# Batched image-text embedding, multi-head attention and a gated mixture of experts

A Trainium2 kernel in raw Bass, and a series of changes to it. Each change is traced through the code, then its result is given.

A start-up block loads the weights, turns some of them on TensorE through the four banks of `work`, and splits many of them into high and low parts. The main block runs the segments `pro`, `first`, a device loop over the middle items, `last` and `epi`, each of 108 steps, so that one item's attention overlaps the previous item's feed-forward and the next item's embedding. `plan` places small units of work at steps, and each unit takes the next `work` bank in turn. `filled` and `drained` count the fills and drains of each bank, and further semaphores order probabilities, sums, normalisation and the DMAs of SyncE. Before `run`, every engine waits for the start-up memsets through `prepared`.

## The inputs

The reference program's inputs, by name, type and shape:

~~~text
x: float32 [16, 32, 32, 29]
x_txt: int32 [16, 77]
L0_tok_W: float32 [29, 128]
L0_txt_pos_table: float32 [512, 128]
L0_txt_nest_table: float32 [16, 128]
L0_txt_seg_table: float32 [8, 128]
L0_txt_W: float32 [384, 128]
L0_attn_kernel: float32 [24, 128, 64]
L0_attn_head_kernel: float32 [512, 128]
L0_ffn_ln_scale: float32 [128]
L0_ffn_ln_bias: float32 [128]
L0_ffn_shared_in_w: float32 [512, 128]
L0_ffn_shared_out_w: float32 [128, 256]
L0_ffn_shared_out_b: float32 [128]
L0_ffn_expert_in_w: float32 [512, 128]
L0_ffn_expert_out_weight: float32 [8, 128, 256]
L0_ffn_expert_out_bias: float32 [8, 128]
L0_ffn_group_gate_w: float32 [2, 128]
L0_ffn_expert_gate_w: float32 [8, 128]
L0_ffn_group_bias: float32 [2]
L0_ffn_expert_bias: float32 [8]
~~~

## The kernel

This version passes the check below. Parts that the changes do not touch are left out, as marked.

~~~python
from contextlib import ExitStack
import numpy as np
import concourse.bass as bass
from concourse import mybir
from concourse.alu_op_type import AluOpType as ALU
F32 = mybir.dt.float32
F32R = mybir.dt.float32r
I32 = mybir.dt.int32
ACT = mybir.ActivationFunctionType
AX = mybir.AxisListType
P = 128
B, HW, F = 16, 1024, 29
TXT = 77
T = HW + TXT
TP = T + 1
IMG = HW // P
NT = IMG + 1
TW = NT * P
D = 128
H, DH = 8, 64
PAIRS = H // 2
CHUNK = 368
CHUNKS = [(0, CHUNK), (CHUNK, CHUNK), (2 * CHUNK, TP - 2 * CHUNK)]
NC = len(CHUNKS)
STEPS = NC * NT
ALL = PAIRS * STEPS
GW = 3 * P
E, EG, HID = 8, 4, 256
KC = HID // P
HALF = H * DH // 2
EPS = 1e-5
NEST, SEG = 16, 8
LANES = 4
SB = 3
NP = 3
PROJ = [4 + j for j in range(NT)]
STATS, TURN, GATE, WEIGHTS = 13, 18, 22, 25
EMBED = 60
MAXROW = 23
STORE = 102
PAUSE = ("pause",)
DIV = 4
def rows(t):
    return P if t < IMG else TXT
def queries(j):
    return P if j < IMG else TP - IMG * P
LOAD = {"v": (48, 0, 36), "qk": (48, 95, 130), "max": (16, 50, 0), "maxrow": (10, 50, 0), "sum": (65, 0, 36),
        "proj": (88, 20, 0), "turn1": (30, 50, 50), "turn2": (30, 0, 50), "gate": (60, 180, 0),
        "count": (30, 0, 50), "up": (48, 60, 20), "upx": (48, 60, 36), "shared": (66, 20, 0),
        "expert": (135, 155, 0), "turnx": (20, 0, 40), "embed": (90, 70, 0)}
STEP = (130, 0, 70)
EVEN_MAX, EVEN_V, EVEN_POST = (0, 1, 0), (1, 0, 0), (1, 0.5, 0)
def projections(p):
    return [("qk", p, "kq"[n % 2], n // 2) for n in range(2 * NC)]
def maxima(p):
    units, first_need, seen = [], {}, set()
    for n in range(1, 2 * NC):
        c0, cw = CHUNKS[(n - 1) // 2]
        new = [("max", p, i, j, c) for i in range(2) for j in range(NT) for c in range(n // 2 + 1)
               if j * P + queries(j) <= c0 + cw and (i, j, c) not in seen]
        seen |= {u[2:] for u in new}
        first_need[new[0]] = projections(p)[0 if n == 1 else n:n + 1]
        units += new
    return units, first_need
def load(u):
    return LOAD["upx" if u[0] == "up" and u[2:] == (1, u[3], 1) else u[0]]
def plan(attn, post, prep):
    at = [[] for _ in range(ALL)]
    used = [list(STEP) if attn else [0, 0, 0] for _ in range(ALL)]
    def put(s, u):
        at[s].append(u)
        used[s] = [a + b for a, b in zip(used[s], load(u))]
        if u[0] == "sum":
            for part in range(DIV + 1):
                used[s + 1 + part][1] += 63 if part < DIV else 45
        if load(u) == LOAD["upx"]:
            used[s + 2][1] += 50
    def fill(units, first, last, weights):
        def weighted(loads):
            return sum(w * x for w, x in zip(weights, loads))
        def place(level):
            s, backlog, places = first, 0, []
            for u in units:
                while s <= last and (u == PAUSE or weighted(used[s]) + backlog >= level):
                    backlog = max(0, backlog + weighted(used[s]) - level)
                    s += 1
                    if u == PAUSE:
                        break
                if s > last:
                    return None
                if u != PAUSE:
                    places.append((s, u))
                    backlog += weighted(load(u))
            return places
        level = 50
        while place(level) is None:
            level += 2
        for s, u in place(level):
            put(s, u)
    if attn:
        for q in range(PAIRS * NC - 1):
            put(NT * (q + 1) + 2, ("sum", q))
# ... lines 103 to 119 left out
            used[EMBED + 2 + g][1] += 90
        used[EMBED + 4][1] += 130
        for g in range(3):
            put(EMBED + 11 + g, ("turn1", g))
    for p in range(PAIRS):
        if (attn and p < PAIRS - 1) or (prep and p == PAIRS - 1):
            nxt = (p + 1) % PAIRS
            for n, u in enumerate(projections(nxt)):
                put(STEPS * p + n, u)
            fill(maxima(nxt)[0], STEPS * p + 3, STEPS * p + MAXROW - 1, EVEN_MAX)
            put(STEPS * p + MAXROW, ("maxrow", nxt))
    if attn:
        fill([("v", 1, j) for j in range(NT)], 14, 2 * STEPS - 3, EVEN_V)
    if prep:
        fill([("v", 0, j) for j in range(NT)], EMBED + 15, ALL - 2, EVEN_V)
    if post:
        units = []
        for c in range(3):
            for path in (1, 0):
                units += [("up", c, path, k, half) for k in range(KC) for half in range(2)] + [PAUSE]
            for t in range(3 * c, 3 * c + 3):
                units += [("shared", t), ("expert", t, 0), ("expert", t, 1)]
        fill(units, WEIGHTS + 3, STORE - 2, EVEN_POST)
    return at
class Segment:
    def __init__(self, attn, post, prep, before):
        self.attn, self.post, self.prep = attn, post, prep
        self.ends = post
        self.at = plan(attn, post, prep)
        self.before = before
        self.uses = [0] * LANES
        self.bank, self.order = {}, {}
        n = 0
        for units in self.at:
            for u in units:
                k = n % LANES
                self.bank[u] = k
                self.uses[k] += 1
                self.order[u] = self.uses[k]
                n += 1
    def after(self, times):
        return [b + times * u for b, u in zip(self.before, self.uses)]
    def value(self, it, u):
        k = self.bank[u]
        return it * self.uses[k] + self.before[k] + self.order[u]
def fusion_kernel(nc, x, x_txt, tok_w, pos, nest, seg, txt_w, attn_w, head_w, ln_scale, ln_bias,
# ... lines 166 to 168 left out
    text_dram = nc.dram_tensor("text_rows", (B, TXT, D), F32, kind="Internal").ap()
    resid_dram = nc.dram_tensor("resid_rows", (B, P, NT * D), F32, kind="Internal").ap()
    def sb(stack, name, shape, dt=F32):
        return stack.enter_context(nc.sbuf_tensor(name, shape, dt))
    def sem(name):
        return ctx.enter_context(nc.semaphore(name))
    scores = ctx.enter_context(nc.psum_tensor("scores", [P, SB, 512], F32))
    o_ps = ctx.enter_context(nc.psum_tensor("o_ps", [P, 512], F32))
    work = ctx.enter_context(nc.psum_tensor("work", [P, LANES, 512], F32))
# ... lines 178 to 203 left out
    s_chain = sem("s_chain")
    with ExitStack() as tmp:
        attn_raw = sb(tmp, "attn_raw", [P, 3 * H, DH])
        in_raw = sb(tmp, "in_raw", [P, 2, 4, D])
        out_raw = sb(tmp, "out_raw", [P, 1 + E, HID])
        gates_raw = sb(tmp, "gates_raw", [2 + E, D])
        pos_raw = sb(tmp, "pos_raw", [TXT, D])
        tab_raw = sb(tmp, "tab_raw", [NEST + SEG, D])
        txt_wr = sb(tmp, "txt_wr", [P, 3, D])
        turned = sb(tmp, "turned", [P, 4, 512])
        tabs_n = sb(tmp, "tabs_n", [P, NEST + SEG])
        tabs_s = sb(tmp, "tabs_s", [P, NEST + SEG])
        pos_t = sb(tmp, "pos_t", [P, TXT])
        base = sb(tmp, "base", [TXT, D])
        rows24 = sb(tmp, "rows24", [NEST + SEG, D])
        tok_i = sb(tmp, "tok_i", [B, TXT], I32)
        tok = sb(tmp, "tok", [B, TXT])
        opens = sb(tmp, "opens", [B, TXT])
        closes = sb(tmp, "closes", [B, TXT])
# ... lines 223 to 232 left out
        N_ZEROED = 4
        @block.gpsimd
        def _(pool):
            nc.gpsimd.memset(ident[:], 0.0).then_inc(s_pool, 1)
            pool.wait_ge(s_pool, 1)
            nc.gpsimd.affine_select(out=ident[:], in_=ident[:], compare_op=ALU.not_equal, fill=1.0,
                                    base=0, pattern=[[-1, P]], channel_multiplier=1).then_inc(s_pool, 1)
            nc.gpsimd.iota(iota_e[:], pattern=[[1, NEST]], base=0, channel_multiplier=0,
                           allow_small_or_imprecise_dtypes=True).then_inc(s_pool, 1)
        @block.sync
        def _(sp):
            sp.dma_start(tok_i[:], x_txt).then_inc(loaded, 16)
            sp.dma_start(pos_raw[:], pos[0:TXT, :]).then_inc(raw_loaded, 16)
            sp.dma_start(tab_raw[0:NEST, :], nest).then_inc(raw_loaded, 16)
            sp.dma_start(tab_raw[NEST:NEST + SEG, :], seg).then_inc(raw_loaded, 16)
            sp.dma_start(txt_wr[:], txt_w.rearrange("(a p) n -> p a n", p=P)).then_inc(raw_loaded, 16)
            sp.dma_start(gates_raw[0:2, :], group_w).then_inc(raw_loaded, 16)
            sp.dma_start(gates_raw[2:2 + E, :], expert_w).then_inc(raw_loaded, 16)
            sp.dma_start(in_raw[:, 0], sh_in.rearrange("(a p) n -> p a n", p=P)).then_inc(raw_loaded, 16)
            sp.dma_start(in_raw[:, 1], ex_in.rearrange("(a p) n -> p a n", p=P)).then_inc(raw_loaded, 16)
            sp.dma_start(out_raw[:, 0], sh_out).then_inc(raw_loaded, 16)
            sp.dma_start(out_raw[:, 1:], ex_out.rearrange("e p n -> p e n")).then_inc(raw_loaded, 16)
            sp.dma_start(attn_raw[:], attn_w.rearrange("a p n -> p a n")).then_inc(raw_loaded, 16)
            sp.dma_start(wo[:], head_w.rearrange("(a p) n -> p a n", p=P)).then_inc(raw_loaded, 16)
            sp.dma_start(ln_cols[:, 0:1], ln_scale.rearrange("(p a) -> p a", a=1)).then_inc(raw_loaded, 16)
            sp.dma_start(ln_cols[:, 1:2], ln_bias.rearrange("(p a) -> p a", a=1)).then_inc(raw_loaded, 16)
            sp.dma_start(gate_b[:, 0:2], group_b.rearrange("(a n) -> a n", a=1).broadcast_to((P, 2))).then_inc(raw_loaded, 16)
            sp.dma_start(gate_b[:, 2:2 + E], expert_b.rearrange("(a n) -> a n", a=1).broadcast_to((P, E))).then_inc(raw_loaded, 16)
            sp.wait_ge(zeroed, N_ZEROED)
            for q in range(4):
                sp.dma_start(bias_rows[32 * q:32 * q + E, q, :], ex_out_b).then_inc(raw_loaded, 16)
                sp.dma_start(bias_rows[32 * q + E:32 * q + E + 1, q, :],
                             sh_out_b.rearrange("(a n) -> a n", a=1)).then_inc(raw_loaded, 16)
                sp.dma_start(tok_blocks[32 * q:32 * q + F, q, :], tok_w).then_inc(raw_loaded, 16)
            sp.wait_ge(s_taken, 11)
            sp.dma_start(text_dram.rearrange("b t d -> t b d"), text_h[:]).then_inc(s_stored, 16)
            sp.wait_ge(s_stored, 16)
            sp.wait_ge(raw_loaded, 16 * 28)
# ... lines 271 to 274 left out
        NG = len(groups)
        @block.tensor
        def _(pe):
            pe.wait_ge(raw_loaded, 16 * 28)
            pe.wait_ge(s_pool, 2)
            nc.tensor.transpose(work[:, 0, 0:2 + E], gates_raw[:], ident[0:2 + E, 0:2 + E])
            nc.tensor.transpose(work[:, 0, 16:16 + TXT], pos_raw[:], ident[0:TXT, 0:TXT])
            nc.tensor.transpose(work[:, 0, 128:128 + NEST + SEG], tab_raw[:],
                                ident[0:NEST + SEG, 0:NEST + SEG]).then_inc(s_turned, 1)
            pe.wait_ge(s_dve, 1)
            nc.tensor.transpose(work[0:TXT, 1, 0:B], idx[:, 0, :], ident[0:B, 0:B])
            nc.tensor.transpose(work[0:TXT, 1, B:2 * B], idx[:, 1, :], ident[0:B, 0:B]).then_inc(s_turned, 1)
            pe.wait_ge(s_taken, 1)
            nc.tensor.matmul(work[0:TXT, 2, 0:D], pos_t[:], txt_wr[:, 0, :], start=True, stop=True)
            nc.tensor.matmul(work[0:NEST + SEG, 2, D:2 * D], tabs_n[:], txt_wr[:, 1, :], start=True, stop=False)
            nc.tensor.matmul(work[0:NEST + SEG, 2, D:2 * D], tabs_s[:], txt_wr[:, 2, :],
                             start=False, stop=True).then_inc(s_turned, 1)
            pe.wait_ge(s_taken, 3)
            for g in range(4):
                for i in range(4):
                    last = nc.tensor.transpose(work[0:NEST + SEG, g, i * TXT:(i + 1) * TXT],
                                               onehot[:, 4 * g + i, :], ident[0:TXT, 0:TXT])
                last.then_inc(s_turned, 1)
            for g in range(4):
                pe.wait_ge(s_taken, 4 + g)
                for i in range(4):
                    last = nc.tensor.matmul(work[0:TXT, g, i * D:(i + 1) * D],
                                            hot_t[:, 4 * g + i, :], rows24[:], start=True, stop=True)
                last.then_inc(s_turned, 1)
            for g, group in enumerate(groups):
                pe.wait_ge(s_taken, 8 + g)
                for i, (src, _) in enumerate(group):
                    last = nc.tensor.transpose(work[:, g % LANES, i * P:(i + 1) * P], src, ident[:])
                last.then_inc(s_turned, 1)
        @block.scalar
        def _(act):
            act.wait_ge(raw_loaded, 16 * 28)
            v = attn_raw[:].rearrange("p (h w) n -> p w h n", w=3)
            nc.scalar.copy(wqk_hi[:, 0], v[:, 0])
            nc.scalar.copy(wqk_hi[:, 1], v[:, 1])
            nc.scalar.copy(wv_hi[:].rearrange("p (h n) -> p h n", h=H), v[:, 2]).then_inc(s_hi, 1)
        @block.vector
        def _(dve):
            nc.vector.memset(bias_rows[:], 0.0).then_inc(zeroed, 1)
            nc.vector.memset(tok_blocks[:], 0.0).then_inc(zeroed, 1)
            nc.vector.memset(ones[:], 1.0).then_inc(zeroed, 1)
            nc.vector.memset(one_b[:], 1.0).then_inc(zeroed, 1)
            done = [0]
            chain = s_chain
            def then(ins):
                done[0] += 1
                ins.then_inc(chain, 1)
                dve.wait_ge(chain, done[0])
            dve.wait_ge(loaded, 16)
# ... lines 329 to 346 left out
            nc.vector.tensor_copy(idx[:, 1, :], low[:]).then_inc(s_dve, 1)
            dve.wait_ge(s_turned, 1)
            nc.vector.tensor_copy(gate_w[:], work[:, 0, 0:2 + E])
            nc.vector.tensor_copy(pos_t[:], work[:, 0, 16:16 + TXT])
            nc.vector.memset(tabs_n[:, NEST:], 0.0)
            nc.vector.memset(tabs_s[:, 0:NEST], 0.0)
            nc.vector.tensor_copy(tabs_n[:, 0:NEST], work[:, 0, 128:128 + NEST])
            nc.vector.tensor_copy(tabs_s[:, NEST:], work[:, 0, 128 + NEST:128 + NEST + SEG]).then_inc(s_taken, 1)
            dve.wait_ge(s_turned, 2)
            then(nc.vector.tensor_copy(idx_t[:].rearrange("p a b -> p (a b)"), work[0:TXT, 1, 0:2 * B]))
            dve.wait_ge(s_pool, 3)
            for w, (a, n) in enumerate(((0, NEST), (NEST, SEG))):
                last = nc.vector.tensor_tensor(onehot[:, :, a:a + n],
                                               idx_t[:, w, :].unsqueeze(2).broadcast_to((TXT, B, n)),
                                               iota_e[:, 0:n].unsqueeze(1).broadcast_to((TXT, B, n)), ALU.is_equal)
            last.then_inc(s_taken, 1)
            dve.wait_ge(s_turned, 3)
            then(nc.vector.tensor_copy(base[:], work[0:TXT, 2, 0:D]))
            nc.vector.tensor_copy(rows24[:], work[0:NEST + SEG, 2, D:2 * D]).then_inc(s_taken, 1)
            for g in range(4):
                dve.wait_ge(s_turned, 4 + g)
                nc.vector.tensor_copy(hot_t[:, 4 * g:4 * g + 4, :].rearrange("p a b -> p (a b)"),
                                      work[0:NEST + SEG, g, 0:4 * TXT]).then_inc(s_taken, 1)
            for g in range(4):
                dve.wait_ge(s_turned, 8 + g)
                nc.vector.tensor_tensor(text_h[:, 4 * g:4 * g + 4, :],
                                        work[0:TXT, g, :].rearrange("p (a b) -> p a b", a=4),
                                        base[:].unsqueeze(1).broadcast_to((TXT, 4, D)), ALU.add).then_inc(s_taken, 1)
            for g, group in enumerate(groups):
                dve.wait_ge(s_turned, 12 + g)
                n = len(group) * P
                then(nc.vector.tensor_copy(turned[:, g % 4, 0:n], work[:, g % LANES, 0:n]))
                if g < 2:
                    then(nc.vector.tensor_copy(up_hi[:, g].rearrange("p a n -> p (a n)"), turned[:, g % 4, :]))
                    nc.vector.tensor_tensor(up_lo[:, g].rearrange("p a n -> p (a n)"), turned[:, g % 4, :],
                                            up_hi[:, g].rearrange("p a n -> p (a n)"), ALU.subtract).then_inc(s_taken, 1)
                    continue
                for i in range(len(group)):
                    m = 4 * (g - 2) + i
                    e, k = m // KC, m % KC
                    src = turned[:, g % 4, i * P:(i + 1) * P]
                    if e == 0:
                        ins = nc.vector.tensor_copy(down_sh[:, k, :], src)
                    else:
                        hi, lo = down_hi[:, k, (e - 1) * D:e * D], down_lo[:, k, (e - 1) * D:e * D]
                        then(nc.vector.tensor_copy(hi, src))
                        ins = nc.vector.tensor_tensor(lo, src, hi, ALU.subtract)
                    if i < len(group) - 1:
                        then(ins)
                ins.then_inc(s_taken, 1)
            dve.wait_ge(s_hi, 1)
            v = attn_raw[:].rearrange("p (h w) n -> p w h n", w=3)
            nc.vector.tensor_tensor(wqk_lo[:, 0], v[:, 0], wqk_hi[:, 0], ALU.subtract)
            nc.vector.tensor_tensor(wqk_lo[:, 1], v[:, 1], wqk_hi[:, 1], ALU.subtract)
            nc.vector.tensor_tensor(wv_lo[:].rearrange("p (h n) -> p h n", h=H), v[:, 2],
                                    wv_hi[:].rearrange("p (h n) -> p h n", h=H), ALU.subtract)
    yt_hi = sb(ctx, "yt_hi", [P, TW], F32R)
    yt_lo = sb(ctx, "yt_lo", [P, TW], F32R)
    q_a = [[sb(ctx, f"q_a{r}{i}", [P, TP], F32R) for i in range(2)] for r in range(2)]
    k_a = [[sb(ctx, f"k_a{r}{i}", [P, TP], F32R) for i in range(2)] for r in range(2)]
# ... lines 407 to 466 left out
    norm_ready = [sem(f"norm_ready{n}") for n in range(2)]
    flat_split = sem("flat_split")
    sel_ready = sem("sel_ready")
    sel_exp = sem("sel_exp")
    counted = sem("counted")
    tanh_ready = sem("tanh_ready")
    hid_hi_ready = sem("hid_hi_ready")
    hid_split = sem("hid_split")
    sp_passed = sem("sp_passed")
    prepared = sem("prepared")
    last_max = [maxima(p)[0][-1] for p in range(PAIRS)]
    max_needs = {}
    for p in range(PAIRS):
        max_needs.update(maxima(p)[1])
    pro = Segment(False, False, True, [0] * LANES)
    first = Segment(True, False, True, pro.after(1))
    loop = Segment(True, True, True, first.after(1))
    last = Segment(True, True, False, loop.after(B - 2))
    epi = Segment(False, True, False, last.after(1))
    def wait(eng, s, v):
        if not isinstance(v, int) or v > 0:
            eng.wait_ge(s, v)
    def wait_filled(eng, seg, it, u):
        wait(eng, filled[seg.bank[u]], seg.value(it, u))
    def wait_drained(eng, seg, it, *units):
        for k in range(LANES):
            of_bank = [u for u in units if seg.bank[u] == k]
            if of_bank:
                wait(eng, drained[k], seg.value(it, max(of_bank, key=seg.order.get)))
    def wait_bank(eng, seg, it, u, *needed):
        wait(eng, drained[seg.bank[u]], seg.value(it, u) - 1)
        wait_drained(eng, seg, it, *[n for n in needed if seg.bank[n] != seg.bank[u]])
    def run(eng, step):
        def iteration(seg, it, b):
            for s in range(ALL):
                step(seg, it, b, s)
        iteration(pro, 0, -1)
        iteration(first, 0, 0)
        with eng.Fori(1, B - 1) as b:
            iteration(loop, b - 1, b)
        iteration(last, 0, B - 1)
        iteration(epi, 0, B)
    def cut(s):
        return s // STEPS, s % STEPS // NT, s % NT
    def summed(s):
        return (NT - 1) * (s // NT) + max(s % NT, 1)
    block = ctx.enter_context(nc.Block())
    @block.tensor
    def _(pe):
# ... lines 516 to 635 left out
        def weigh(seg, it, b, s):
            p, c, t = cut(s)
            pe.wait_ge(probs_ready, 2 * (ALL * b + s + 1))
            if s == 0:
                for k in range(LANES):
                    wait(pe, drained[k], it * seg.uses[k] + seg.before[k])
            if s == ALL // 2:
                wait_drained(pe, seg, it, *[("v", 1, j) for j in range(NT)])
            if t == 0:
                wait(pe, heads_out, PAIRS * NC * b + s // NT)
            cw, n = CHUNKS[c][1], rows(t)
            for i in range(2):
                h = 2 * p + i
                mm = nc.tensor.matmul(o_ps[64 * i:64 * i + 64, 0:cw], values[0:n, t, h * DH:(h + 1) * DH],
                                      probs[0:n, s % NP, i, 0:cw], start=(t == 0), stop=(t == NT - 1))
            mm.then_inc(probs_used, 1)
# ... lines 652 to 656 left out
                weigh(seg, it, b - 1, ALL - 1)
            if seg.attn and s > 0:
                early = len(units) // 2 if s % NT else 0
                for u in units[:early]:
                    unit(seg, it, b, u)
                units = units[early:]
                weigh(seg, it, b, s - 1)
            for u in units:
                unit(seg, it, b, u)
        pe.wait_ge(prepared, 1)
        run(pe, step)
    @block.scalar
    def _(act):
        def unit(seg, it, b, u):
            k, kind = seg.bank[u], u[0]
            w = work[:, k, :]
            if kind not in ("v", "qk", "sum", "turn1", "turn2", "count", "up", "turnx") or (kind == "up" and u[4]):
                return
            wait_filled(act, seg, it, u)
            if kind == "v":
                _, half, j = u
                wait(act, probs_used, ALL * b if half else ALL * b + ALL // 2)
                nc.scalar.copy(values[:, j, half * HALF:(half + 1) * HALF], w[:, 0:HALF]).then_inc(drained[k], 1)
            elif kind == "qk":
                _, p, what, c = u
                c0, cw = CHUNKS[c]
                for i in range(2):
                    src = w[64 * i:64 * i + 64, 0:cw]
                    a, z = (k_a, k_a) if what == "k" else (q_a, q_b)
                    nc.scalar.copy(a[p % 2][i][0:64, c0:c0 + cw], src)
                    o = 64 if what == "k" else 0
                    nc.scalar.copy(z[p % 2][i][o:o + 64, c0:c0 + cw], src).then_inc(qk_hi, 1)
            elif kind == "sum":
                q = u[1]
                cw = CHUNKS[q % NC][1]
                nc.scalar.copy(sums[:, q % 2, 0, 0:cw], w[:, 0:cw]).then_inc(drained[k], 1)
            elif kind == "turn1":
                g = u[1]
                nc.scalar.copy(yt_hi[:, g * GW:(g + 1) * GW], w[:, 0:GW]).then_inc(yt_hi_ready, 1)
            elif kind == "turn2":
                g = u[1]
                nc.scalar.activation(normed[:, g * GW:(g + 1) * GW], w[:, 0:GW], ACT.Identity,
                                     bias=ln_cols[:, 1:2], scale=ln_cols[:, 0:1]).then_inc(drained[k], 1)
            elif kind == "count":
                nc.scalar.copy(counts_t[:], w[:, 0:3 * P]).then_inc(drained[k], 1)
            elif kind == "turnx":
                nc.scalar.copy(x_t, w[:, 0:2 * P]).then_inc(drained[k], 1)
            elif kind == "up":
                _, c, path, k2, half = u
                nc.scalar.activation(hid[:, path, k2, :], w[:, 0:GW], ACT.Tanh, scale=0.5).then_inc(tanh_ready, 1)
        def normalise(n, item, src, g):
            act.wait_ge(shift_ready[n], item + 1)
            for j in range(3 * g, 3 * g + 3):
                nc.scalar.activation(normed[:, j * D:(j + 1) * D], src[:, j, :], ACT.Identity,
                                     bias=shift[n][:, j:j + 1], scale=rstd[n][:, j:j + 1]).then_inc(norm_ready[n], 1)
        def heads(seg, it, b, q):
            act.wait_ge(probs_used, ALL * b + NT * (q + 1))
            if q < NC and seg.post:
                wait_filled(act, seg, it, ("proj", 3 * q + 2))
            c0, cw = CHUNKS[q % NC]
            nc.scalar.copy(heads_t[:, q // NC, c0:c0 + cw], o_ps[:, 0:cw]).then_inc(heads_out, 1)
        def step(seg, it, b, s):
            if seg.attn:
                p, c, t = cut(s)
                wait(act, probs_used, ALL * b + s - NP + 1)
                if not isinstance(b, int) or b > 0 or s >= NP:
                    wait(act, sums_done, (NT - 1) * PAIRS * NC * b + summed(s - NP))
                cw, n = CHUNKS[c][1], rows(t)
                for i in range(2):
                    h = 2 * s + i
                    act.wait_ge(scores_ready, 2 * ALL * b + h + 1)
                    nc.scalar.activation(probs[0:n, s % NP, i, 0:cw], scores[0:n, h % SB, 0:cw], ACT.Exp,
                                         scale=DH ** -0.5).then_inc(probs_ready, 1)
                if t == 0 and s > 0:
                    heads(seg, it, b, s // NT - 1)
            if s == 0 and seg.ends:
                heads(seg, it, b - 1, PAIRS * NC - 1)
            if seg.post and s == GATE + 2:
                act.wait_ge(sel_ready, b)
                nc.scalar.activation(e_exp[:], e_sel[:], ACT.Exp).then_inc(sel_exp, 1)
            for u in seg.at[s]:
                unit(seg, it, b, u)
            if seg.post and TURN - 2 <= s <= TURN:
                normalise(1, b - 1, h_out, s - TURN + 2)
            if seg.prep and EMBED + 8 <= s <= EMBED + 10:
                normalise(0, b + 1, h_in, s - EMBED - 8)
            for u in seg.at[s - 1] if s > 0 else []:
                if load(u) == LOAD["upx"]:
                    wait_drained(act, seg, it, u)
                    nc.scalar.copy(hid_hi[:, u[3], :], hid[:, 1, u[3], :]).then_inc(hid_hi_ready, 1)
        act.wait_ge(prepared, 1)
        run(act, step)
    @block.vector
    def _(dve):
        done = [0]
        inverted = {}
        def then(ins):
            done[0] += 1
            ins.then_inc(s_chain, 1)
            dve.wait_ge(s_chain, done[0])
        def unit(seg, it, b, u):
            k, kind = seg.bank[u], u[0]
            w = work[:, k, :]
# ... lines 760 to 762 left out
            if kind == "qk":
# ... lines 764 to 766 left out
                for i in range(2):
# ... lines 768 to 772 left out
                    else:
                        ins = nc.vector.tensor_tensor(q_a[p % 2][i][64:128, c0:c0 + cw], src,
                                                      q_b[p % 2][i][0:64, c0:c0 + cw], ALU.subtract)
                ins.then_inc(drained[k], 1)
            elif kind == "max":
                _, p, i, j, c = u
# ... lines 779 to 851 left out
        def split_flat(seg, it, c):
            wait_drained(dve, seg, it, ("turn2", c))
            src = normed[:, c * GW:(c + 1) * GW]
            then(nc.vector.tensor_copy(flat_hi[:], src))
            nc.vector.tensor_tensor(flat_lo[:], src, flat_hi[:], ALU.subtract).then_inc(flat_split, 1)
        def statistics(src, tiles):
            for j in tiles:
                ins = nc.vector.bn_stats(stats[:, j, :], src[:, j, :])
            return ins
        def moments(n):
            nc.vector.tensor_tensor(mean2[:], stats[:, :, 1], stats[:, :, 4], ALU.add)
            nc.vector.tensor_tensor(msq[:], stats[:, :, 2], stats[:, :, 5], ALU.add)
            then(nc.vector.tensor_tensor(mdiff[:], stats[:, :, 1], stats[:, :, 4], ALU.subtract))
            nc.vector.tensor_scalar(neg_mean[n][:], mean2[:], -0.5, None, ALU.mult)
            then(nc.vector.scalar_tensor_tensor(out=mdiff[:], in0=mdiff[:], scalar=0.25, in1=mdiff[:],
                                                op0=ALU.mult, op1=ALU.mult))
            ins = nc.vector.scalar_tensor_tensor(out=var[n][:], in0=msq[:], scalar=1.0 / D, in1=mdiff[:],
                                                 op0=ALU.mult, op1=ALU.add)
            then(ins)
            scale, eps = (1.0 + EPS, EPS * EPS) if n else (1.0, EPS)
            nc.vector.tensor_scalar(var[n][:], var[n][:], scale, eps, ALU.mult, ALU.add).then_inc(var_ready[n], 1)
        def choose_group():
            nc.vector.tensor_tensor(g_on[:, 0, :], logits[:, :, 0], logits[:, :, 1], ALU.is_ge)
            then(nc.vector.tensor_tensor(g_on[:, 1, :], logits[:, :, 1], logits[:, :, 0], ALU.is_gt))
            for g, o in ((0, e_tmp), (1, e_sel)):
                ins = nc.vector.tensor_tensor(o[:], logits[:, :, 2 + g * EG:2 + (g + 1) * EG],
                                              g_on[:, g, :].unsqueeze(2).broadcast_to((P, NT, EG)), ALU.mult)
            then(ins)
            then(nc.vector.tensor_tensor(e_sel[:], e_sel[:], e_tmp[:], ALU.add))
            then(nc.vector.tensor_reduce(e_max[:], e_sel[:], AX.X, ALU.max))
        def rank_experts():
            for d in (1, 2, 3):
                nc.vector.tensor_tensor(beats[:, d - 1, :, 0:EG - d], e_sel[:, :, d:], e_sel[:, :, 0:EG - d], ALU.is_gt)
            then(nc.vector.tensor_copy(rank[:], four[:].unsqueeze(1).broadcast_to((P, NT, EG))))
            nc.vector.tensor_tensor(e_sel[:], e_sel[:], e_max[:].unsqueeze(2).broadcast_to((P, NT, EG)),
                                    ALU.subtract).then_inc(sel_ready, 1)
            for d in (1, 2, 3):
                m = beats[:, d - 1, :, 0:EG - d]
                then(nc.vector.tensor_tensor(rank[:, :, 0:EG - d], rank[:, :, 0:EG - d], m, ALU.add))
                then(nc.vector.tensor_tensor(rank[:, :, d:], rank[:, :, d:], m, ALU.subtract))
            then(nc.vector.tensor_scalar(rank[:], rank[:], 1.5, None, ALU.is_lt))
        def weights(b):
            for g in range(2):
                nc.vector.tensor_tensor(counts[:, 0:NT, g * EG:(g + 1) * EG], rank[:],
                                        g_on[:, g, :].unsqueeze(2).broadcast_to((P, NT, EG)), ALU.mult)
            nc.vector.memset(counts[:, 0:NT, E:E + 1], 1.0).then_inc(counted, 1)
            dve.wait_ge(sel_exp, b)
            nc.vector.tensor_tensor(e_tmp[:], e_exp[:], rank[:], ALU.mult)
# ... lines 900 to 906 left out
            for g in range(2):
                ins = nc.vector.tensor_tensor(comb[:, :, g * EG:(g + 1) * EG], e_tmp[:],
                                              g_on[:, g, :].unsqueeze(2).broadcast_to((P, NT, EG)), ALU.mult)
            then(ins)
        def step(seg, it, b, s):
            if s == 0:
                if done[0]:
                    nc.vector.sem_clear(s_chain)
                done[0] = 0
            for u in seg.at[s - 2] if s > 1 else []:
                if load(u) == LOAD["upx"]:
                    _, c, _, k2, _ = u
                    dve.wait_ge(hid_hi_ready, 3 * KC * (b - 1) + KC * c + k2 + 1)
                    nc.vector.tensor_tensor(hid_lo[:, k2, :], hid[:, 1, k2, :], hid_hi[:, k2, :],
                                            ALU.subtract).then_inc(hid_split, 1)
            for u in seg.at[s]:
                unit(seg, it, b, u)
            for part in range(DIV + 1):
                for u in seg.at[s - 1 - part] if s > part else []:
                    if u[0] == "sum":
                        divide(seg, it, b, u[1], part)
            if seg.post:
                for g in range(3):
                    if s == PROJ[3 * g + 2] + 1:
                        wait_drained(dve, seg, it, *[("proj", j) for j in range(3 * g, 3 * g + 3)])
                        then(statistics(h_out, range(3 * g, 3 * g + 3)))
# ... lines 933 to 939 left out
                    weights(b)
            if seg.prep:
                for g in range(2):
                    if s == EMBED + 2 + g:
                        wait_drained(dve, seg, it, ("embed", g))
                        then(statistics(h_in, range(4 * g, 4 * g + 4 + g)))
                if s == EMBED + 4:
                    moments(0)
        nc.vector.sem_clear(s_chain)
        for r in range(2):
            for i in range(2):
                nc.vector.memset(q_b[r][i][64:128, :].bitcast(F32), 0.0)
                then(nc.vector.memset(k_b[r][i][64:128, :].bitcast(F32), 0.0))
                nc.vector.memset(k_b[r][i][64:65, :].bitcast(F32), 1.0)
        nc.vector.memset(heads_t[:], 0.0)
        nc.vector.memset(part_max[:], 0.0)
        nc.vector.memset(h_in[:], 0.0)
        nc.vector.memset(minus_half[:], -0.5)
        nc.vector.memset(four[:, 0:1], 0.0)
        nc.vector.memset(four[:, 1:2], 1.0)
        nc.vector.memset(four[:, 2:3], 2.0)
        nc.vector.memset(four[:, 3:4], 3.0)
        nc.vector.memset(counts[:], 0.0).then_inc(prepared, 1)
        dve.wait_ge(prepared, 1)
        run(dve, step)
    @block.gpsimd
    def _(pool):
        def root(n, item):
            pool.wait_ge(var_ready[n], item + 1)
            nc.gpsimd.tensor_tensor(rstd[n][:], var[n][:], minus_half[:], ALU.pow).then_inc(rstd_ready[n], 1)
            pool.wait_ge(rstd_ready[n], item + 1)
            nc.gpsimd.tensor_tensor(shift[n][:], neg_mean[n][:], rstd[n][:], ALU.mult).then_inc(shift_ready[n], 1)
        def step(seg, it, b, s):
            if seg.post and s == STATS:
                root(1, b - 1)
            if seg.prep and s == EMBED + 4:
                root(0, b + 1)
            if not seg.attn:
                return
            p, c, t = cut(s)
            if t == 0:
                return
            q = s // NT
            cw, n = CHUNKS[c][1], rows(t)
            pool.wait_ge(probs_ready, 2 * (ALL * b + s + 1))
            acc = sums[0:n, q % 2, :, 0:cw]
            if t == 1:
                if not isinstance(b, int) or b > 0 or q >= 2:
                    pool.wait_ge(heads_scaled, PAIRS * NC * b + q - 1)
                nc.gpsimd.tensor_tensor(acc, probs[:, (s - 1) % NP, :, 0:cw], probs[:, s % NP, :, 0:cw],
                                        ALU.add).then_inc(sums_done, 1)
            else:
                pool.wait_ge(sums_done, (NT - 1) * (PAIRS * NC * b + q) + t - 1)
                nc.gpsimd.tensor_tensor(acc, acc, probs[0:n, s % NP, :, 0:cw], ALU.add).then_inc(sums_done, 1)
        pool.wait_ge(prepared, 1)
        run(pool, step)
    @block.sync
    def _(sp):
        def wait_then(sem_wait, *args):
            sem_wait(*args)
            sp.sem_inc(sp_passed, 1)
        x_rows = x.rearrange("b h w f -> b (h w) f").rearrange("b (p j) f -> b p j f", j=IMG)
        out_img = out[:, 0:HW, :].rearrange("b (p j) d -> b p j d", j=IMG)
        def seed(n):
            sp.dma_start(h_in[:, 0:IMG, :], pe_table.rearrange("(p j) d -> p j d", j=IMG)).then_inc(seeded, 16)
            sp.dma_start(h_in[0:TXT, IMG, :], text_dram[n]).then_inc(seeded, 16)
        def step(seg, it, b, s):
            if seg.post and s == 0:
                wait_then(sp.wait_ge, resid_stored, 16 * b)
                sp.dma_start(h_out[:].rearrange("p a n -> p (a n)"), resid_dram[b - 1]).then_inc(resid_loaded, 16)
            if seg.prep and s == 30:
                if seg.post:
                    wait_then(wait_drained, sp, seg, it, ("count",))
                sp.dma_start(counts[:, 0:IMG, 0:F], x_rows[b + 1]).then_inc(x_loaded, 16)
                wait_then(wait, sp, norm_ready[0], NT * (b + 1))
                seed(b + 1)
            if seg.prep and s == EMBED + 3:
                wait_then(wait_drained, sp, seg, it, ("embed", 1))
                sp.dma_start(resid_dram[b + 1], h_in[:].rearrange("p a n -> p (a n)")).then_inc(resid_stored, 16)
                wait_then(sp.wait_ge, resid_stored, 16 * (b + 2))
            for u in seg.at[s]:
                if u[0] == "maxrow":
                    wait_then(wait_drained, sp, seg, it, u)
                    for i in range(2):
                        row = q_b[u[1] % 2][i][64:65, :].bitcast(F32)
                        r = i * NT
                        sp.dma_start(row[:, 0:HW].rearrange("p (a n) -> p a n", a=IMG),
                                     max_rows[r:r + IMG, :].bitcast(F32)).then_inc(max_loaded, 16)
                        sp.dma_start(row[:, HW:TP], max_rows[r + IMG:r + NT, 0:TP - HW].bitcast(F32)).then_inc(max_loaded, 16)
            if seg.post and s == STORE:
                wait_then(wait_drained, sp, seg, it, ("expert", NT - 1, 1))
                sp.dma_start(out_img[b - 1], h_out[:, 0:IMG, :]).then_inc(out_stored, 16)
                sp.dma_start(out[b - 1, HW:T, :], h_out[0:TXT, IMG, :]).then_inc(out_stored, 16)
                wait_then(sp.wait_ge, out_stored, 32 * b)
        sp.wait_ge(prepared, 1)
        run(sp, step)
    ctx.close()
_INS = ['x', 'x_txt', 'L0_tok_W', 'L0_txt_pos_table', 'L0_txt_nest_table', 'L0_txt_seg_table', 'L0_txt_W',
        'L0_attn_kernel', 'L0_attn_head_kernel', 'L0_ffn_ln_scale', 'L0_ffn_ln_bias', 'L0_ffn_shared_in_w',
        'L0_ffn_shared_out_w', 'L0_ffn_shared_out_b', 'L0_ffn_expert_in_w', 'L0_ffn_expert_out_weight',
        'L0_ffn_expert_out_bias', 'L0_ffn_group_gate_w', 'L0_ffn_expert_gate_w', 'L0_ffn_group_bias',
        'L0_ffn_expert_bias']
def position_table():
    position = np.arange(HW, dtype=np.float32)[:, None]
    div_term = np.exp(np.arange(0, D, 2, dtype=np.float32) * np.float32(-np.log(10000.0) / D))
    table = np.zeros((HW, D), dtype=np.float32)
    table[:, 0::2] = np.sin(position * div_term)
    table[:, 1::2] = np.cos(position * div_term)
    return table
def kernel(**inputs):
# ... lines 1050 to 1053 left out
    for name in _INS + ["pe_table"]:
        a = np.ascontiguousarray(inputs[name] if name in inputs else position_table())
        arrays[f"in_{name}_dram"] = a
        args.append(nc.dram_tensor(f"in_{name}_dram", a.shape, mybir.dt.from_np(a.dtype), kind="ExternalInput").ap())
    args.append(nc.dram_tensor("out_0_dram", (B, T, D), F32, kind="ExternalOutput").ap())
# ... lines 1059 to 1062 left out
~~~

## The check

Each version is built for the chip and then run in the instruction-level simulator with its race detector on. The run must end, and the outputs must be finite and agree with the reference within bounds. A version can fail by a data race (a PSUM bank conflict among them), a semaphore race, a deadlock, NaN or inf, wrong values, a read of memory that it has not written, or a refusal by the build. The simulator fills memory that was never written with NaN and refuses most reads of bytes that still belong to an earlier tile.

## Change 1, to the kernel above

~~~diff
--- before.py
+++ after.py
@@ -210,7 +210,6 @@
         pos_raw = sb(tmp, "pos_raw", [TXT, D])
         tab_raw = sb(tmp, "tab_raw", [NEST + SEG, D])
         txt_wr = sb(tmp, "txt_wr", [P, 3, D])
-        turned = sb(tmp, "turned", [P, 4, 512])
         tabs_n = sb(tmp, "tabs_n", [P, NEST + SEG])
         tabs_s = sb(tmp, "tabs_s", [P, NEST + SEG])
         pos_t = sb(tmp, "pos_t", [P, TXT])
@@ -313,6 +312,18 @@
             nc.scalar.copy(wqk_hi[:, 0], v[:, 0])
             nc.scalar.copy(wqk_hi[:, 1], v[:, 1])
             nc.scalar.copy(wv_hi[:].rearrange("p (h n) -> p h n", h=H), v[:, 2]).then_inc(s_hi, 1)
+            for g, group in enumerate(groups):
+                act.wait_ge(s_turned, 12 + g)
+                w = work[:, g % LANES, :]
+                if g < 2:
+                    nc.scalar.copy(up_hi[:, g].rearrange("p a n -> p (a n)"), w).then_inc(s_hi, 1)
+                    continue
+                for i in range(len(group)):
+                    m = 4 * (g - 2) + i
+                    e, k = m // KC, m % KC
+                    dst = down_sh[:, k, :] if e == 0 else down_hi[:, k, (e - 1) * D:e * D]
+                    ins = nc.scalar.copy(dst, w[:, i * P:(i + 1) * P])
+                ins.then_inc(s_hi, 1)
         @block.vector
         def _(dve):
             nc.vector.memset(bias_rows[:], 0.0).then_inc(zeroed, 1)
@@ -373,28 +384,20 @@
                                         work[0:TXT, g, :].rearrange("p (a b) -> p a b", a=4),
                                         base[:].unsqueeze(1).broadcast_to((TXT, 4, D)), ALU.add).then_inc(s_taken, 1)
             for g, group in enumerate(groups):
-                dve.wait_ge(s_turned, 12 + g)
-                n = len(group) * P
-                then(nc.vector.tensor_copy(turned[:, g % 4, 0:n], work[:, g % LANES, 0:n]))
+                dve.wait_ge(s_hi, 2 + g)
+                w = work[:, g % LANES, :]
                 if g < 2:
-                    then(nc.vector.tensor_copy(up_hi[:, g].rearrange("p a n -> p (a n)"), turned[:, g % 4, :]))
-                    nc.vector.tensor_tensor(up_lo[:, g].rearrange("p a n -> p (a n)"), turned[:, g % 4, :],
+                    nc.vector.tensor_tensor(up_lo[:, g].rearrange("p a n -> p (a n)"), w,
                                             up_hi[:, g].rearrange("p a n -> p (a n)"), ALU.subtract).then_inc(s_taken, 1)
                     continue
                 for i in range(len(group)):
                     m = 4 * (g - 2) + i
                     e, k = m // KC, m % KC
-                    src = turned[:, g % 4, i * P:(i + 1) * P]
-                    if e == 0:
-                        ins = nc.vector.tensor_copy(down_sh[:, k, :], src)
-                    else:
-                        hi, lo = down_hi[:, k, (e - 1) * D:e * D], down_lo[:, k, (e - 1) * D:e * D]
-                        then(nc.vector.tensor_copy(hi, src))
-                        ins = nc.vector.tensor_tensor(lo, src, hi, ALU.subtract)
-                    if i < len(group) - 1:
-                        then(ins)
+                    if e > 0:
+                        cols = slice((e - 1) * D, e * D)
+                        ins = nc.vector.tensor_tensor(down_lo[:, k, cols], w[:, i * P:(i + 1) * P],
+                                                      down_hi[:, k, cols], ALU.subtract)
                 ins.then_inc(s_taken, 1)
-            dve.wait_ge(s_hi, 1)
             v = attn_raw[:].rearrange("p (h w) n -> p w h n", w=3)
             nc.vector.tensor_tensor(wqk_lo[:, 0], v[:, 0], wqk_hi[:, 0], ALU.subtract)
             nc.vector.tensor_tensor(wqk_lo[:, 1], v[:, 1], wqk_hi[:, 1], ALU.subtract)
@@ -473,7 +476,9 @@
     hid_hi_ready = sem("hid_hi_ready")
     hid_split = sem("hid_split")
     sp_passed = sem("sp_passed")
+    cleared = sem("cleared")
     prepared = sem("prepared")
+    PREPARED = 2
     last_max = [maxima(p)[0][-1] for p in range(PAIRS)]
     max_needs = {}
     for p in range(PAIRS):
@@ -663,7 +668,7 @@
                 weigh(seg, it, b, s - 1)
             for u in units:
                 unit(seg, it, b, u)
-        pe.wait_ge(prepared, 1)
+        pe.wait_ge(prepared, PREPARED)
         run(pe, step)
     @block.scalar
     def _(act):
@@ -744,7 +749,7 @@
                 if load(u) == LOAD["upx"]:
                     wait_drained(act, seg, it, u)
                     nc.scalar.copy(hid_hi[:, u[3], :], hid[:, 1, u[3], :]).then_inc(hid_hi_ready, 1)
-        act.wait_ge(prepared, 1)
+        act.wait_ge(prepared, PREPARED)
         run(act, step)
     @block.vector
     def _(dve):
@@ -946,21 +951,20 @@
                 if s == EMBED + 4:
                     moments(0)
         nc.vector.sem_clear(s_chain)
+        nc.vector.memset(counts[:], 0.0)
+        nc.vector.memset(h_in[:, IMG, :], 0.0).then_inc(cleared, 1)
         for r in range(2):
             for i in range(2):
-                nc.vector.memset(q_b[r][i][64:128, :].bitcast(F32), 0.0)
                 then(nc.vector.memset(k_b[r][i][64:128, :].bitcast(F32), 0.0))
                 nc.vector.memset(k_b[r][i][64:65, :].bitcast(F32), 1.0)
-        nc.vector.memset(heads_t[:], 0.0)
+        nc.vector.memset(heads_t[:, :, TP:], 0.0)
         nc.vector.memset(part_max[:], 0.0)
-        nc.vector.memset(h_in[:], 0.0)
         nc.vector.memset(minus_half[:], -0.5)
         nc.vector.memset(four[:, 0:1], 0.0)
         nc.vector.memset(four[:, 1:2], 1.0)
         nc.vector.memset(four[:, 2:3], 2.0)
-        nc.vector.memset(four[:, 3:4], 3.0)
-        nc.vector.memset(counts[:], 0.0).then_inc(prepared, 1)
-        dve.wait_ge(prepared, 1)
+        nc.vector.memset(four[:, 3:4], 3.0).then_inc(prepared, 1)
+        dve.wait_ge(prepared, PREPARED)
         run(dve, step)
     @block.gpsimd
     def _(pool):
@@ -991,7 +995,11 @@
             else:
                 pool.wait_ge(sums_done, (NT - 1) * (PAIRS * NC * b + q) + t - 1)
                 nc.gpsimd.tensor_tensor(acc, acc, probs[0:n, s % NP, :, 0:cw], ALU.add).then_inc(sums_done, 1)
-        pool.wait_ge(prepared, 1)
+        for r in range(2):
+            for i in range(2):
+                ins = nc.gpsimd.memset(q_b[r][i][64:128, :].bitcast(F32), 0.0)
+        ins.then_inc(prepared, 1)
+        pool.wait_ge(prepared, PREPARED)
         run(pool, step)
     @block.sync
     def _(sp):
@@ -1031,7 +1039,7 @@
                 sp.dma_start(out_img[b - 1], h_out[:, 0:IMG, :]).then_inc(out_stored, 16)
                 sp.dma_start(out[b - 1, HW:T, :], h_out[0:TXT, IMG, :]).then_inc(out_stored, 16)
                 wait_then(sp.wait_ge, out_stored, 32 * b)
-        sp.wait_ge(prepared, 1)
+        wait_then(sp.wait_ge, cleared, 1)
         run(sp, step)
     ctx.close()
 _INS = ['x', 'x_txt', 'L0_tok_W', 'L0_txt_pos_table', 'L0_txt_nest_table', 'L0_txt_seg_table', 'L0_txt_W',
~~~

The change moves the high-part weight copies to ScalarE, drops `turned`, and splits the start-up memsets among VectorE and GpSimd, with `cleared` releasing SyncE and `prepared` counted to 2. Two things are to be checked: whether every `work` bank is refilled only after both engines have read it, and whether SyncE's writes to `counts`, `h_in` and `q_b` all follow the memsets of those bytes.

`s_taken` counts 1 to 3 for the first copies and the `onehot` comparison, 4 to 7 for `hot_t`, 8 to 11 for `text_h`, then one per group. With `pe.wait_ge(s_taken, 8 + g)`, groups 0 to 3 follow the `text_h` reads of banks 0 to 3, and each later group follows VectorE's increment for group g - 4, which used the same bank. `s_hi` is 1 after `wv_hi` and 2 + g after ScalarE's last copy of group g, and VectorE waits for that before it subtracts. The increment that frees a bank therefore stands behind both reads, including the `down_sh` slices that only ScalarE reads.

`cleared` sits on the `h_in[:, IMG, :]` memset, issued after that of `counts`; the Trainium skill's TensorE page states that VectorE is strict FIFO. `seed` itself fills the other `h_in` slots. SyncE writes `q_b` only once `maxrow` is drained. ScalarE's `unit` returns for that kind, so VectorE drains it, after `prepared` has reached 2 with GpSimd's last `q_b` memset. Each SyncE write follows its zeros.

Verdict: it passes the check.

Result: the version passed the check.

## Change 2, to the kernel above

~~~diff
--- before.py
+++ after.py
@@ -946,14 +946,14 @@
                 if s == EMBED + 4:
                     moments(0)
         nc.vector.sem_clear(s_chain)
+        nc.vector.memset(counts[:], 0.0)
+        nc.vector.memset(h_in[:, IMG, :], 0.0).then_inc(prepared, 1)
         for r in range(2):
             for i in range(2):
-                nc.vector.memset(q_b[r][i][64:128, :].bitcast(F32), 0.0)
                 then(nc.vector.memset(k_b[r][i][64:128, :].bitcast(F32), 0.0))
                 nc.vector.memset(k_b[r][i][64:65, :].bitcast(F32), 1.0)
-        nc.vector.memset(heads_t[:], 0.0)
+        nc.vector.memset(heads_t[:, :, TP:], 0.0)
         nc.vector.memset(part_max[:], 0.0)
-        nc.vector.memset(h_in[:], 0.0)
         nc.vector.memset(minus_half[:], -0.5)
         nc.vector.memset(four[:, 0:1], 0.0)
         nc.vector.memset(four[:, 1:2], 1.0)
~~~

The change reorders and narrows the start-up memsets on VectorE, removes the one for `q_b`, and adds an increment of `prepared` after the `h_in` memset. Two things are to be checked: whether rows 64 to 127 of each `q_b` are written before anything reads them, and whether `prepared` reaching 1 implies that all start-up memsets, including the final one of `counts`, have finished.

The removed memset of `q_b[r][i][64:128, :]` was the only printed writer of rows 65 to 127: ScalarE fills rows 0 to 63, and the `maxrow` DMA fills row 64. By the printed lines those rows stay unwritten, a possible fault of its own. In `pro` the first `projections` stand at step 81, long after SyncE's load at step 30, so the fault below comes first.

`prepared` now has two increments, one on the `h_in` memset and one on the closing `nc.vector.memset(counts[:], 0.0).then_inc(prepared, 1)`. Every engine still waits for 1, which the first supplies while VectorE has the `k_b` memsets and the rest ahead of it. In `pro`, `seg.post` is False, so SyncE meets no wait before it loads item 0 into `counts[:, 0:IMG, 0:F]`. TensorE, released too, turns those rows; its lines are left out, but ScalarE copies the `turnx` bank into `x_t`.

In this block VectorE waits only on its own `s_chain` until the closing memset. Nothing orders those zeros after the load or after TensorE's read of `counts`, so they race with both.

Verdict: it fails with a data race.

Result: the version failed with a data race.

~~~text
RaceCondition: Single-core race (core 0)
WRITE(counts) without proper synchronization with prior op READ(counts) which is PE instruction #67, but this WRITE is only synchronized with PE instructions through #66.
Prior Instruction I-407 :  PE Matmult wait:S[x_loaded]>=16 out=[dt.float32@work_set:[[2048, 128], [1, 128]]] in=[dt.float32@ident_set:[[128, 128], [1, 128]], dt.float32@counts_set:[[384, 128], [1, 128]]] start_tensor_calc=True stop_tensor_calc=True is_transpose=True tile_size=(128, 128) tile_position=(0, 0) 
Current Instruction I-11861 : DVE Memset out=[dt.float32@counts_set:[[384, 128], [1, 384]]] mode=Const constant=0  update:S[prepared]++1
~~~

## Change 3, on top of change 1

~~~diff
--- before.py
+++ after.py
@@ -35,7 +35,7 @@
 NP = 3
 PROJ = [4 + j for j in range(NT)]
 STATS, TURN, GATE, WEIGHTS = 13, 18, 22, 25
-EMBED = 60
+EMBED = 59
 MAXROW = 23
 STORE = 102
 PAUSE = ("pause",)
@@ -476,9 +476,8 @@
     hid_hi_ready = sem("hid_hi_ready")
     hid_split = sem("hid_split")
     sp_passed = sem("sp_passed")
-    cleared = sem("cleared")
     prepared = sem("prepared")
-    PREPARED = 2
+    PREPARED = 3
     last_max = [maxima(p)[0][-1] for p in range(PAIRS)]
     max_needs = {}
     for p in range(PAIRS):
@@ -952,7 +951,7 @@
                     moments(0)
         nc.vector.sem_clear(s_chain)
         nc.vector.memset(counts[:], 0.0)
-        nc.vector.memset(h_in[:, IMG, :], 0.0).then_inc(cleared, 1)
+        nc.vector.memset(h_in[:, IMG, :], 0.0).then_inc(prepared, 1)
         for r in range(2):
             for i in range(2):
                 then(nc.vector.memset(k_b[r][i][64:128, :].bitcast(F32), 0.0))
@@ -1039,7 +1038,7 @@
                 sp.dma_start(out_img[b - 1], h_out[:, 0:IMG, :]).then_inc(out_stored, 16)
                 sp.dma_start(out[b - 1, HW:T, :], h_out[0:TXT, IMG, :]).then_inc(out_stored, 16)
                 wait_then(sp.wait_ge, out_stored, 32 * b)
-        wait_then(sp.wait_ge, cleared, 1)
+        wait_then(sp.wait_ge, prepared, 1)
         run(sp, step)
     ctx.close()
 _INS = ['x', 'x_txt', 'L0_tok_W', 'L0_txt_pos_table', 'L0_txt_nest_table', 'L0_txt_seg_table', 'L0_txt_W',
~~~

The change lowers `EMBED` to 59 and removes `cleared`, so that the early VectorE memsets increment `prepared`, SyncE waits for it to reach 1, and the others wait for 3. Two things are to be checked: whether `prepared` at 1 implies that the memsets of `counts` and `h_in` have finished, and whether `normalise(0, ...)` overwrites `normed` only after the current item's last read.

`prepared` has three increments: VectorE's on the `h_in[:, IMG, :]` memset, VectorE's on `four[:, 3:4]`, and GpSimd's on its last `q_b` memset. The four waits for `PREPARED`, now 3, need all of them. SyncE's `wait_then(sp.wait_ge, prepared, 1)` needs any one. GpSimd waits for nothing in this block before its four memsets, and no line orders them against VectorE's. The value 1 can thus come from VectorE, with `counts` and `h_in` cleared, or from GpSimd, with both clears pending. That is a semaphore race on `prepared`.

When GpSimd's increment is first, SyncE meets no further wait before its first loads in `pro`: `seg.post` is False, and `NT * (b + 1)` is 0 for b = -1. Its loads into `counts` and into slot `IMG` of `h_in` may then land before VectorE's zeros, which wipe them.

`normalise(0, ...)` now stands at steps 67 to 69, behind `shift_ready[0]`, whose chain starts with `moments(0)` at step 63. All of that lies inside `run`, and SyncE's faulty wait stands ahead of its `run`, so the fault is met there.

Verdict: it fails with a semaphore race.

Result: the version failed with a semaphore race.

~~~text
SemaphoreRace: SP (I-17156) waits for semaphore $149 prepared >= 1, which can be met by Pool (I-15652) (incremented it to 1) and also by DVE (I-11802) (incremented it to 2): on hardware the wait may pass after either.
~~~
